# A change to a kernel

A Trainium2 kernel in raw Bass. Each change is traced through the code before it is run; then its result is given, and at the end why.

## The inputs

From the reference program:

~~~python
kernel_name = 'mk_xattn_ffn_d1_seqx_r4_a789c2'
~~~

The reference program's inputs, by name, type and shape:

~~~text
x: float32 [4, 512, 256]
ctx_1024: float32 [4, 512, 256]
L0_xattn_Wq: float32 [256, 256]
L0_xattn_bq: float32 [256]
L0_xattn_Wo: float32 [256, 256]
L0_xattn_bo: float32 [256]
L0_ffn_gate_w: float32 [8, 256]
L0_ffn_gate_b: float32 [8]
L0_ffn_w1: float32 [8, 256, 352]
L0_ffn_b1: float32 [8, 352]
L0_ffn_w3: float32 [8, 256, 352]
L0_ffn_b3: float32 [8, 352]
L0_ffn_w2: float32 [8, 352, 256]
L0_ffn_b2: float32 [8, 256]
L0_ffn_sw1: float32 [256, 352]
L0_ffn_sb1: float32 [352]
L0_ffn_sw3: float32 [256, 352]
L0_ffn_sb3: float32 [352]
L0_ffn_sw2: float32 [352, 256]
L0_ffn_sb2: float32 [256]
~~~

## The kernel

This version passes the check below. Parts that the changes do not touch are left out, as marked.

~~~python
from contextlib import ExitStack
import concourse.bass as bass
from concourse import mybir
ALU = mybir.AluOpType
ACT = mybir.ActivationFunctionType
AX_X = mybir.AxisListType.X
F32 = mybir.dt.float32
BF16 = mybir.dt.bfloat16
I32 = mybir.dt.int32
P = 128
EPS = 1e-5
TOP_K = 2
def xattn_moe_kernel(nc, x, ctx_in, wq, bq, wo, bo, gate_wt, gate_b, w1, b1, w3, b3, w2, b2,
                     sw1, sb1, sw3, sb3, sw2, sb2, out):
    B, S, D = x.shape
    T = B * S
    NT = T // P
    TB = S // P
    DK = 16
    H = D // DK
    GH = 4
    NG = H // GH
    KC = D // P
    E, _, F = w1.shape
    FC = -(-F // P)
    FL = F - (FC - 1) * P
    MAX_BLOCKS = (T * TOP_K + E * (P - 1)) // P
    assert S == 512 and D == 256 and H == 16 and FL % 32 == 0 and FL < P
    SCALE = float(DK) ** -0.5
# ... lines 30 to 37 stand in the diff
        def sb(name, shape, dt=F32):
            return stack.enter_context(nc.sbuf_tensor(name, shape, dt))
        def sem(name):
            return stack.enter_context(nc.semaphore(name))
        xres = sb("xres", [P, NT, D])
        xn = sb("xn", [P, NT, D])
# ... lines 44 to 47 left out
        ident = sb("ident", [P, P])
        ident_b = sb("ident_b", [P, P], BF16)
        stats = sb("stats", [P, TB, 6])
        mv = sb("mv", [P, TB, 2])
        var = sb("var", [P, TB])
        lnv = sb("lnv", [P, TB])
        y0 = sb("y0", [P, TB])
        newt = sb("newt", [P, TB])
        rstd = sb("rstd", [P, TB])
# ... lines 57 to 65 left out
        sb13_sb = sb("sb13_sb", [P, FC, 2])
        gw_sb = sb("gw_sb", [P, KC, E])
        gb_sb = sb("gb_sb", [P, E])
        W13_N, W2_N, B13_N = E * KC * 2 * F, E * FC * D, E * 2 * F
        QK_N, V_N, PR_N, VG_N = NG * GH * S // 2, NT * D, 8 * S, 2 * TB * GH * 32
        arena = sb("arena", [P, max(W13_N + W2_N + B13_N, 2 * QK_N + V_N + PR_N + VG_N)])
# ... lines 72 to 78 stand in the diff
        v_grp = arena[:, o:o + VG_N].rearrange("p (r j h d) -> p r j h d", r=2, j=TB, h=GH)
        w13_sb = arena[:, 0:W13_N].rearrange("p (e k f) -> p e k f", e=E, k=KC)
        w2_sb = arena[:, W13_N:W13_N + W2_N].rearrange("p (e c d) -> p e c d", e=E, c=FC)
        b13_sb = arena[:, W13_N + W2_N:W13_N + W2_N + B13_N].rearrange("p (e f) -> p e f", e=E)
        PB = [("cst", 2 * TB * D), ("xT", KC * S), ("cT", KC * S), ("kf", KC * S), ("qf", KC * S),
              ("qparts", 3 * KC * S // 2), ("kparts", 3 * KC * S // 2)]
        FB = [("x2T", KC * T), ("lgT", S), ("sa", 2 * S), ("sz", 2 * S), ("shT", FC * S)]
# ... lines 86 to 89 left out
        def carve(parts):
            at, got = 0, {}
# ... lines 92 to 103 left out
        x2T = fb["x2T"].rearrange("p (k t) -> p k t", k=KC)
        lgT = fb["lgT"]
        sh_a = fb["sa"].rearrange("p (r s) -> p r s", r=2)
        sh_z = fb["sz"].rearrange("p (r s) -> p r s", r=2)
        sh_hT = fb["shT"].rearrange("p (c s) -> p c s", c=FC)
# ... lines 109 to 143 left out
        ps = stack.enter_context(nc.psum_tensor("ps", [P, 8, 512], F32))
# ... lines 145 to 151 left out
        s_ew = sem("s_ew")
        s_x = [sem(f"s_x{b}") for b in range(B)]
        s_c = [sem(f"s_c{r}") for r in range(2)]
# ... lines 155 to 160 stand in the diff
        s_cTp = sem("s_cTp")
        s_xTp = sem("s_xTp")
        s_cT = sem("s_cT")
# ... lines 164 to 172 left out
        s_kd = sem("s_kd")
        s_qd = sem("s_qd")
        s_st = [sem(f"s_st{g}") for g in range(NG)]
        s_mrow = [sem(f"s_mrow{g}") for g in range(NG)]
        s_ones = sem("s_ones")
        s_rp = sem("s_rp")
        s_rc = sem("s_rc")
# ... lines 180 to 182 left out
        s_exp = sem("s_exp")
        s_pv = sem("s_pv")
        s_pvc = sem("s_pvc")
        s_vg = sem("s_vg")
        s_norm = sem("s_norm")
        s_gTp = sem("s_gTp")
        s_gT = sem("s_gT")
        s_gp = sem("s_gp")
        s_ge = sem("s_ge")
        s_glp = sem("s_glp")
        s_gl = sem("s_gl")
# ... lines 194 to 200 left out
        s_a1 = sem("s_a1")
        s_z1 = sem("s_z1")
        s_h1 = sem("s_h1")
        s_dn1 = sem("s_dn1")
        s_y1 = sem("s_y1")
# ... lines 206 to 220 left out
        def loop(eng, lo, hi, body):
            with eng.Fori(lo, hi) as i:
                body(i)
        def pairs(eng, n, body):
# ... lines 225 to 230 stand in the diff
        def ring_base(b):
            return PRE + PER + (PER + TB) * (b - 1) if not isinstance(b, int) or b else PRE
        def step_units(g, with_wo, with_s1, with_m):
            units = []
            for t in range(TB):
                if t == 1 and with_m:
                    units.append(("m", 0))
                if with_s1:
# ... lines 239 to 245 left out
        def batch_units(b):
            at, offs = 0, []
# ... lines 248 to 251 left out
        def bank_of(b, k):
            return (ring_base(b if isinstance(b, int) and b == 0 else 1) + k) % 3
        RING_END = ring_base(B - 1) + batch_units(B - 1)[1]
        block = stack.enter_context(nc.Block())
        @block.sync
        def _(sp):
            sp.dma_start(wq_sb[:, :, :], wq.rearrange("(k p) e -> p k e", p=P)).then_inc(s_wq, 16)
            sp.dma_start(bq_sb[:, :], bq.rearrange("(k p) -> p k", p=P)).then_inc(s_bq, 16)
            sp.wait_ge(s_const, 3)
            def load(b, r, n):
# ... lines 262 to 269 stand in the diff
                if b < 2:
                    load(b, b, 0)
                sp.dma_start(xres[:, TB * b:TB * b + TB, :], x_v[b]).then_inc(s_x[b], 16)
            for g in range(NG):
                for j in range(GH):
                    h = GH * g + j
                    sp.dma_start(wo_sb[32 * j:32 * j + DK, g, :], wo[DK * h:DK * h + DK, :]).then_inc(s_wo, 16)
            sp.dma_start(wo_sb[DK:DK + 1, 0, :], bo.rearrange("(a d) -> a d", a=1)).then_inc(s_wo, 16)
# ... lines 278 to 280 left out
            sp.dma_start(sw2_sb[0:FL, FC - 1, :], sw2[(FC - 1) * P:F, :]).then_inc(s_sw, 16)
            sp.dma_start(sw2_sb[FL:FL + 1, FC - 1, :], sb2.rearrange("(a d) -> a d", a=1)).then_inc(s_sw, 16)
            for n, bias in enumerate((sb1, sb3)):
                sp.dma_start(sb13_sb[:, 0:FC - 1, n], bias[0:(FC - 1) * P].rearrange("(c p) -> p c", p=P)).then_inc(s_sw, 16)
                sp.dma_start(sb13_sb[0:FL, FC - 1, n:n + 1], bias[(FC - 1) * P:F].rearrange("(p a) -> p a", a=1)).then_inc(s_sw, 16)
            sp.dma_start(gw_sb[:, :, :], gate_wt.rearrange("(k p) e -> p k e", p=P)).then_inc(s_sw, 16)
            sp.dma_start(gb_sb[:, :], gate_b.rearrange("(a e) -> a e", a=1).to_broadcast([P, E])).then_inc(s_sw, 16)
            sp.dma_start(xs_dram.rearrange("(n p) d -> p n d", p=P),
                         zrow[:, :].rearrange("p (a d) -> p a d", a=1).to_broadcast([P, MAX_BLOCKS, D])).then_inc(s_zero, 16)
# ... lines 290 to 317 stand in the diff
                _, _, _ = kinds(b, 0)
                last = isinstance(b, int) and b == B - 1
                for g in range(NG):
# ... lines 321 to 330 left out
            sp.wait_ge(s_vg, NG * B)
# ... lines 332 to 335 left out
            sp.dma_start(w2_sb[0:FL, :, FC - 1, :], w2[:, (FC - 1) * P:F, :].rearrange("e p d -> p e d")).then_inc(s_ew, 16)
            sp.dma_start(w2_sb[FL:FL + 1, :, FC - 1, :], b2.rearrange("(a e) d -> a e d", a=1)).then_inc(s_ew, 16)
            for n, bias in enumerate((b1, b3)):
                sp.dma_start(b13_sb[:, :, n * F:n * F + F],
                             bias.rearrange("(a e) f -> a e f", a=1).to_broadcast([P, E, F])).then_inc(s_ew, 16)
            sp.wait_ge(s_scat, 16 * TOP_K * NT)
# ... lines 342 to 359 left out
            for j in range(NT):
                sp.wait_ge(s_fin, j + 1)
                sp.dma_start(out_v[j], xres[:, j, :]).then_inc(s_out, 16)
            sp.wait_ge(s_out, 16 * NT)
        @block.gpsimd
        def _(pool):
            chain = [0]
            def link(ins):
                chain[0] += 1
                ins.then_inc(s_pool, 1)
                pool.wait_ge(s_pool, chain[0])
# ... lines 371 to 382 left out
            pool.iota(iota_e[:, :], [[1, E]], base=-E, channel_multiplier=0,
                      allow_small_or_imprecise_dtypes=True).then_inc(s_const, 1)
            pool.iota(iota_n[:, :], [[1, MAX_BLOCKS]], base=0, channel_multiplier=0,
                      allow_small_or_imprecise_dtypes=True).then_inc(s_const, 1)
            pool.iota(iota_c[:, :], [[P, NT]], base=0, channel_multiplier=0,
                      allow_small_or_imprecise_dtypes=True).then_inc(s_const, 1)
            link(pool.memset(tB[:, :, :], 0.0))
            pool.memset(tB[:, :, DK:DK + 1], 1.0).then_inc(s_const, 1)
# ... lines 391 to 397 stand in the diff
                pool.wait_ge(s_vp, 2 * b + 4)
                pool.tensor_tensor(kf[:, :, :], kf[:, :, :], kparts[:, 0, :, :], ALU.subtract).then_inc(s_pool, 1)
                pool.wait_ge(s_pool, 6 + 3 * b)
# ... lines 401 to 404 left out
                split(b)
            def v_group(b, g):
                i = NG * b + g
# ... lines 408 to 414 stand in the diff
            pool.wait_ge(s_route, 1)
            pool.wait_ge(s_zero, 16)
            for j in range(NT):
                for k in range(TOP_K):
                    pool.indirect_dma_start(
                        out=xs_dram, out_offset=bass.IndirectOffsetOnAxis(ap=slot[:, k, j:j + 1], axis=0),
# ... lines 421 to 423 left out
            for j in range(NT):
                if j >= 4:
                    pool.wait_ge(s_fin, j - 3)
                for k in range(TOP_K):
                    pool.indirect_dma_start(
                        out=gath[:, j % 4, k, :], out_offset=None, in_=os_dram,
                        in_offset=bass.IndirectOffsetOnAxis(ap=slot[:, k, j:j + 1], axis=0)).then_inc(s_g[j % 4], 16)
        @block.scalar
        def _(act):
            for s, n in ((s_cT, 2), (s_xT, 2), (s_kf, 2), (s_qf, 2), (s_exp, 2), (s_gT, 2), (s_ge, 1),
                         (s_xbe, 1), (s_h, 2), (s_hT, 1)):
                act.sem_inc(s, n)
            act.wait_ge(s_bq, 16)
            act.activation(bqs_sb[:, :], bq_sb[:, :], ACT.Copy, scale=SCALE).then_inc(s_act, 1)
            def rstd_guess(n):
                act.wait_ge(s_var, n + 1)
# ... lines 440 to 446 stand in the diff
                    act.wait_ge(s_cTp, 2 * b + c + 1)
                    act.activation(cT[:, c, :], ps[:, 2 + c, :], ACT.Copy).then_inc(s_cT, 1)
                act.wait_ge(s_qp, 2 * b + 2)
                for c in range(KC):
                    act.wait_ge(s_xTp, 2 * b + c + 1)
                    act.activation(xT[:, c, :], ps[:, c, :], ACT.Copy).then_inc(s_xT, 1)
# ... lines 453 to 463 left out
            loop(act, 0, B, evac)
            def exps(i):
                for t in range(TB):
                    act.wait_ge(s_pv, TB * i + t + 1)
                    for q in range(2):
                        act.wait_ge(s_s2, 2 * TB * i + 2 * t + q + 1)
                        r = 4 * (t % 2) + 2 * q
# ... lines 471 to 485 stand in the diff
            def shared(b):
                def first(c):
                    n = FC * b + c
                    rows = P if c < FC - 1 else FL
                    act.wait_ge(s_up1, n + 1)
                    act.activation(sh_a[0:rows, c % 2, :], ps[0:rows, 2 * (c % 2), :], ACT.Identity,
                                   bias=sb13_sb[0:rows, c, 0:1]).then_inc(s_a1, 1)
                def silu(c):
                    n = FC * b + c
                    rows = P if c < FC - 1 else FL
                    act.wait_ge(s_z1, n + 1)
                    if c == 0:
                        act.wait_ge(s_dn1, 4 * b + 4)
                    act.activation(sh_hT[0:rows, c, :], sh_z[0:rows, c % 2, :], ACT.Silu).then_inc(s_h1, 1)
                first(0)
                first(1)
                silu(0)
                first(2)
                silu(1)
                silu(2)
            loop(act, 0, B, shared)
            def x_evac(n, par):
                act.wait_ge(s_xbp, n + 3)
                act.wait_ge(s_up, n + 1)
                act.activation(xbT[:, par, :, :], ps[:, 0, 0:D].rearrange("p (k s) -> p k s", k=KC),
                               ACT.Copy).then_inc(s_xbe, 1)
# ... lines 512 to 515 left out
            def h_evac(n, par):
# ... lines 517 to 520 left out
                act.activation(e_hT[0:FL, par, FC - 1, :], ps[0:FL, 5, (FC - 1) * P:FC * P], ACT.Copy).then_inc(s_hT, 1)
# ... lines 522 to 532 left out
                h_evac(n, n % 2)
        @block.vector
# ... lines 535 to 586 stand in the diff
                dve.wait_ge(s_dve, c0 + 2)
                dve.tensor_copy(qparts[:, 1, :, :], qf[:, :, :]).then_inc(s_dve, 1)
                dve.wait_ge(s_dve, c0 + 3)
                dve.tensor_tensor(qparts[:, 2, :, :], qf[:, :, :], qparts[:, 1, :, :], ALU.subtract).then_inc(s_qs, 1)
            loop(dve, 0, B, project)
            at[0] += 3 * B
            STEP = GH * TB + 1 + 3
            A0 = at[0]
            def scores_tile(n, bank, u, par):
                dve.wait_ge(s_rp, n + 1)
                dve.tensor_reduce(nmax[:, par, u:u + 1], ps[:, BR + bank, :], AX_X, ALU.max, negate=True).then_inc(s_rc, 1)
            def max_parts(n, par, last_unit, c0):
                dve.wait_ge(s_rc, 3 + last_unit + 1)
                dve.wait_ge(s_rp, last_unit + 1)
                dve.tensor_copy(mparts[:, 0, :], nmax[:, par, :]).then_inc(s_dve, 1)
                dve.wait_ge(s_dve, c0 + 1)
                dve.tensor_tensor(mparts[:, 1, :], nmax[:, par, :], mparts[:, 0, :], ALU.subtract).then_inc(s_mp, 1)
            def max_rows(n, bank, after):
                dve.wait_ge(s_rp, n + 1)
# ... lines 606 to 622 stand in the diff
            dve.wait_ge(s_const, 11)
            for n in range(2):
                for u in range(GH * TB):
                    k = n * (GH * TB + 1) + u
                    scores_tile(k, k % 3, u, n)
                if n == 0:
                    max_parts(0, 0, GH * TB - 1, A0)
                    m_unit = GH * TB
                    max_rows(m_unit, m_unit % 3, lambda: None)
                    dve.wait_ge(s_mT, 1)
                    dve.sem_inc(s_rc, 1)
            max_parts(1, 1, PRE - 1, A0 + 1)
            A1 = A0 + 2
            def steps(b):
                offs, total = batch_units(b)
                rb = ring_base(b)
                for g in range(NG):
                    i = NG * b + g
                    with_wo, with_s1, with_m = kinds(b, g)
# ... lines 642 to 666 stand in the diff
            steps(0)
            loop(dve, 1, B - 1, steps)
            steps(B - 1)
            normalise(NG * B - 1, NG - 1, A1 + 3 * (NG * B) - 4)
            for j in range(TB):
# ... lines 672 to 688 stand in the diff
                dve.wait_ge(s_dve, c[0])
            def over_e(v):
                return v.rearrange("p (j a) -> p j a", a=1).to_broadcast([P, NT, E])
            def over_j(v):
                return v.rearrange("p (a e) -> p a e", a=1).to_broadcast([P, NT, E])
# ... lines 694 to 700 left out
            for k in range(TOP_K):
                link(dve.reduce_max(rt1[:, :], bia[:, :, :], axis=AX_X))
                link(dve.tensor_tensor(cand[:, :, :], bia[:, :, :], over_e(rt1[:, :]), ALU.is_equal))
                link(dve.tensor_tensor(cand[:, :, :], cand[:, :, :], over_j(iota_e[:, :]), ALU.mult))
                link(dve.tensor_reduce(rt2[:, :], cand[:, :, :], AX_X, ALU.min))
                link(dve.tensor_tensor(oneh[:, k, :, :], over_j(iota_e[:, :]), over_e(rt2[:, :]), ALU.is_equal))
                link(dve.tensor_tensor(cand[:, :, :], sco[:, :, :], oneh[:, k, :, :], ALU.mult))
                link(dve.reduce_sum(rw[:, k, :], cand[:, :, :], axis=AX_X))
                if k + 1 < TOP_K:
# ... lines 710 to 715 stand in the diff
            link(dve.memset(cum[:, 0, :], 0.0))
            for j in range(NT):
                link(dve.tensor_tensor(cum[:, j + 1, :], whole[:, j, :], cum[:, j, :], ALU.add))
            link(dve.tensor_tensor(cmpc[:, :, :],
                                   cum[:, NT, :].rearrange("p (e a) -> p e a", a=1).to_broadcast([P, E, NT]),
                                   iota_c[:, :].rearrange("p (a n) -> p a n", a=1).to_broadcast([P, E, NT]), ALU.is_gt))
# ... lines 722 to 733 left out
            link(dve.tensor_tensor(cand[:, :, :], before, cum[:, 0:NT, :], ALU.add))
            link(dve.tensor_tensor(cand[:, :, :], cand[:, :, :], over_j(off[:, :]), ALU.add))
            for k in range(TOP_K):
# ... lines 737 to 761 stand in the diff
            dve.wait_ge(s_ew, 16 * (3 * E + 4))
            def blocks(n, par):
                ex = dve.value_load(blk[0:1, bass.ds(n, 1)], min_val=0, max_val=E - 1)
                dve.wait_ge(s_up, n + 3)
                dve.tensor_tensor(e_a[:, :], ps[:, 1 + 2 * par, 0:F], b13_sb[:, ex, 0:F], ALU.add).then_inc(s_dve, 1)
                dve.tensor_tensor(e_c[:, :], ps[:, 2 + 2 * par, 0:F], b13_sb[:, ex, F:2 * F], ALU.add).then_inc(s_upc, 1)
                dve.wait_ge(s_dve, A3 + 1 + n)
                dve.wait_ge(s_upc, n + 3)
                dve.wait_ge(s_h, n + 1)
                dve.tensor_tensor(e_z[:, par, :], e_a[:, :], e_c[:, :], ALU.mult).then_inc(s_z, 1)
# ... lines 772 to 786 left out
            for j in range(NT):
                dve.wait_ge(s_g[j % 4], 32 * (j // 4) + 32)
                dve.scalar_tensor_tensor(xres[:, j, :], gath[:, j % 4, 0, :], rw[:, 0, j:j + 1], xres[:, j, :],
                                         ALU.mult, ALU.add).then_inc(s_dve, 1)
                dve.wait_ge(s_dve, A4 + j + 1)
                dve.scalar_tensor_tensor(xres[:, j, :], gath[:, j % 4, 1, :], rw[:, 1, j:j + 1], xres[:, j, :],
                                         ALU.mult, ALU.add).then_inc(s_fin, 1)
        @block.tensor
        def _(pe):
            for s, n in ((s_kp, 2), (s_qp, 2), (s_vp, 2), (s_pv, 2), (s_glp, 1), (s_dn1, 4), (s_xbp, 2),
                         (s_up, 2), (s_hp, 2), (s_o, 2)):
                pe.sem_inc(s, n)
            pe.wait_ge(s_const, 11)
            pe.wait_ge(s_wq, 16)
            def project(b, par, r):
# ... lines 802 to 807 left out
                pe.wait_ge(s_xn, b + 1)
                pe.wait_ge(s_xT, 2 * b + 2)
                for c in range(KC):
                    for j in range(TB):
                        ins = pe.transpose(ps[:, c, P * j:P * j + P], xn_tile(b, j, c), ident[:, :])
                    ins.then_inc(s_xTp, 1)
# ... lines 814 to 834 left out
            def xn_tile(b, j, c):
                return xn[:, TB * b + j, P * c:P * c + P]
# ... lines 837 to 839 left out
            pe.wait_ge(s_qf, 2 + 2 * B)
            pe.wait_ge(s_ones, 3)
# ... lines 842 to 848 stand in the diff
                pe.wait_ge(s_mp, i + 1)
                pe.transpose(ps[0:2 * GH * TB, BR + bank, 0:P // 2].bitcast(BF16),
                             mparts[:, :, :].rearrange("p a b -> p (a b)"), ident_b[:, :]).then_inc(s_rp, 1)
            def out_projection(n, bank, j):
                pe.wait_ge(s_rc, n + 1)
                for g in range(NG):
                    ins = pe.matmul(ps[:, BR + bank, 0:D], aT[:, g, P * j:P * j + P], wo_sb[:, g, :],
                                    start=(g == 0), stop=(g == NG - 1))
                ins.then_inc(s_rp, 1)
            def weighted_sum(i, g, t):
                pe.wait_ge(s_exp, 2 + 2 * TB * i + 2 * t + 2)
                if t == 0:
                    pe.wait_ge(s_pvc, i + 1)
                    pe.wait_ge(s_vg, i + 1)
                for j in range(GH):
                    ins = pe.matmul(ps[32 * j:32 * j + 32, BPV, :], v_grp[:, g % 2, t, j, :],
# ... lines 865 to 871 stand in the diff
                if n == 0:
                    maxima(GH * TB, (GH * TB) % 3, 0)
            def steps(b):
                offs, total = batch_units(b)
                rb = ring_base(b)
                for g in range(NG):
                    i = NG * b + g
                    with_wo, with_s1, with_m = kinds(b, g)
                    k = offs[g]
# ... lines 881 to 893 stand in the diff
                            k += 1
                        if with_s1:
                            for c in range(TB):
                                scores_for_max(rb + k, bank_of(b, k), (g + 2) % NG, t * TB + c)
# ... lines 898 to 902 left out
                    if g == 0 and with_wo:
                        pe.wait_ge(s_norm, NG * b)
                        for j in range(TB):
                            out_projection(rb + k, bank_of(b, k), j)
                            k += 1
            pe.wait_ge(s_wo, 16 * (H + 1))
            steps(0)
# ... lines 910 to 939 stand in the diff
                sel = selb[:, :, :].rearrange("p j e -> p (j e)")
                pe.matmul(ps[:, 4, 0:NT * E], tri[:, :], sel, start=True, stop=True)
                pe.matmul(ps[:, 4, NT * E:2 * NT * E], ones_b[:, :], sel, start=True, stop=True).then_inc(s_cnt, 1)
            def shared(b):
                def up(c):
                    n = FC * b + c
                    rows = P if c < FC - 1 else FL
                    if not (isinstance(b, int) and b == 0 and c < 2):
                        pe.wait_ge(s_z1, n - 1)
                    for half in range(2):
# ... lines 950 to 956 stand in the diff
                pe.wait_ge(s_h1, FC * b + FC)
                pe.wait_ge(s_y1, 2 * b + 1)
                for j in range(TB):
                    for c in range(FC):
                        rows = P if c < FC - 1 else FL + 1
# ... lines 962 to 972 stand in the diff
                pe.wait_ge(s_xbe, n + 1)
                for k in range(KC):
                    ins = pe.transpose(ps[:, 0, P * k:P * k + P], xb[:, par, P * k:P * k + P], ident[:, :])
# ... lines 976 to 978 left out
                for half in range(2):
# ... lines 980 to 983 left out
            def down(n, par):
# ... lines 985 to 987 left out
                for c in range(FC):
                    rows = P if c < FC - 1 else FL
# ... lines 990 to 993 left out
                for c in range(FC):
                    rows = P if c < FC - 1 else FL + 1
# ... lines 996 to 1011 left out
def kernel(**inputs):
    import numpy as _np
# ... lines 1014 to 1017 left out
    arrays, args = {}, []
    for name in _NAMES:
# ... lines 1020 to 1025 stand in the diff
    shape = inputs["x"].shape
    out = nc.dram_tensor("out_x", shape, _mybir.dt.float32, kind="ExternalOutput").ap()
    xattn_moe_kernel(nc, *args, out)
    r = _run(nc, [arrays], core_ids=[0])
    return r.results[0]["out_x"]
~~~

## The check

Each version is built for the chip and then run in the instruction-level simulator with its race detector on. The run must end, and the outputs must be finite and agree with the reference within bounds. A version can fail by a data race, a semaphore race, a deadlock, NaN or inf, wrong values, a read of memory that it has not written, or a refusal by the build. The simulator fills memory that was never written with NaN and refuses most reads of bytes that still belong to an earlier tile.

## Change 1, to the kernel above

~~~diff
--- before.py
+++ after.py
@@ -30,8 +30,8 @@
     x_v = x.rearrange("b (j p) d -> b p j d", p=P)
     ctx_v = ctx_in.rearrange("b (j p) d -> b p j d", p=P)
     out_v = out.rearrange("b (j p) d -> (b j) p d", p=P)
-    q_dram = nc.dram_tensor("q_parts", (B, NG, 3, DK, GH, S), BF16).ap()
-    k_dram = nc.dram_tensor("k_parts", (B, NG, 3, DK, GH, S), BF16).ap()
+    q_dram = nc.dram_tensor("q_parts", (B, 3 * NG, DK, GH * S), BF16).ap()
+    k_dram = nc.dram_tensor("k_parts", (B, 3 * NG, DK, GH * S), BF16).ap()
     xs_dram = nc.dram_tensor("slot_rows", (MAX_BLOCKS * P, D), F32).ap()
     os_dram = nc.dram_tensor("slot_results", (MAX_BLOCKS * P, D), F32).ap()
     with ExitStack() as stack:
@@ -72,7 +72,7 @@
         q_st = arena[:, 0:QK_N].bitcast(BF16).rearrange("p (g h s) -> p g h s", g=NG, h=GH)
         k_st = arena[:, QK_N:2 * QK_N].bitcast(BF16).rearrange("p (g h s) -> p g h s", g=NG, h=GH)
         o = 2 * QK_N
-        v_all = arena[:, o:o + V_N].rearrange("p (j h d) -> p j h d", j=NT, h=H)
+        v_all = arena[:, o:o + V_N].rearrange("p (j g d h) -> p j g d h", j=NT, g=NG, h=GH)
         o += V_N
         probs = arena[:, o:o + PR_N].rearrange("p (r s) -> p r s", r=8)
         o += PR_N
@@ -155,6 +155,7 @@
         s_dve = sem("s_dve")
         s_act = sem("s_act")
         s_pool = sem("s_pool")
+        s_ln = sem("s_ln")
         s_var = sem("s_var")
         s_y0 = sem("s_y0")
         s_xn = sem("s_xn")
@@ -225,6 +226,7 @@
             with eng.Fori(0, n // 2) as r:
                 for par in range(2):
                     body(2 * r + par, par, r)
+        SR = 7 * DK
         PRE = 2 * GH * TB + 1
         PER = NG * (GH * TB + 1)
         BR, BS2, BPV = 0, 3, 7
@@ -262,8 +264,8 @@
                 if n:
                     sp.wait_ge(s_cTp, 2 * (b - 1))
                 sp.dma_start(cst[:, r, :, :], ctx_v[b]).then_inc(s_c[r], 16)
-            sp.sem_inc(s_kd, 16 * 12)
-            sp.sem_inc(s_qd, 16 * 12)
+            sp.sem_inc(s_kd, 16)
+            sp.sem_inc(s_qd, 16)
             for r in range(2):
                 sp.sem_inc(s_os[r], 16)
             for b in range(B):
@@ -290,28 +292,35 @@
             def parts_out(b, par, r):
                 for ready, parts, dram, s in ((s_ks, kparts, k_dram, s_kd), (s_qs, qparts, q_dram, s_qd)):
                     sp.wait_ge(ready, b + 2)
-                    for part in range(3):
-                        for c in range(KC):
-                            for gg in range(2):
-                                sp.dma_start(dram[b, 2 * c + gg, part].rearrange("d h s -> h d s"),
-                                             parts[64 * gg:64 * gg + 64, part, c, :]).then_inc(s, 16)
+                    sp.dma_start(dram[b].rearrange("(n g) d (h s) -> (g d h) n s", g=NG // KC, s=S),
+                                 parts.rearrange("p t k s -> p (t k) s")).then_inc(s, 16)
+            def stacks(b, g):
+                qd, kd = (dram[b].rearrange("(t g) d s -> g t d s", g=NG)[g] for dram in (q_dram, k_dram))
+                for part in range(2):
+                    rows = slice(3 * DK * part, 3 * DK * (part + 1))
+                    sp.dma_start(q_st[rows, g, :, :].rearrange("p h s -> p (h s)"),
+                                 qd[part:part + 1].to_broadcast([3, DK, GH * S])).then_inc(s_st[g], 16)
+                    sp.dma_start(k_st[rows, g, :, :].rearrange("p h s -> p (h s)"), kd).then_inc(s_st[g], 16)
+                rows = slice(6 * DK, 7 * DK)
+                sp.dma_start(q_st[rows, g, :, :].rearrange("p h s -> p (h s)"), qd[2]).then_inc(s_st[g], 16)
+                sp.dma_start(k_st[rows, g, :, :].rearrange("p h s -> p (h s)"), kd[0]).then_inc(s_st[g], 16)
             parts_out(0, 0, 0)
-            for b in range(2, B):
-                load(b, b % 2, 1)
-                parts_out(b - 1, 0, 0)
-            parts_out(B - 1, 0, 0)
-            def stacks(b, g):
-                for dst, dram, rows in ((q_st, q_dram, (0, 0, 0, 1, 1, 2)), (k_st, k_dram, (0, 1, 2, 0, 1, 0))):
-                    for n, part in enumerate(rows):
-                        sp.dma_start(dst[DK * n:DK * n + DK, g, :, :], dram[b, g, part]).then_inc(s_st[g], 16)
-            sp.wait_ge(s_kd, 16 * 12 * (B + 1))
-            sp.wait_ge(s_qd, 16 * 12 * (B + 1))
+            load(2, 0, 1)
+            sp.wait_ge(s_ones, 3)
+            sp.wait_ge(s_kd, 32)
+            sp.wait_ge(s_qd, 32)
             for g in range(NG):
                 stacks(0, g)
+            for b in range(1, B):
+                parts_out(b, 0, 0)
+                if b + 2 < B:
+                    load(b + 2, b % 2, 1)
+            sp.wait_ge(s_kd, 16 * (B + 1))
+            sp.wait_ge(s_qd, 16 * (B + 1))
             def mrow(b, g, n):
                 sp.wait_ge(s_mT, n + 1)
                 for part in range(2):
-                    sp.dma_start(q_st[96 + part:97 + part, g, :, :],
+                    sp.dma_start(q_st[SR + part:SR + part + 1, g, :, :],
                                  mT[GH * TB * part:GH * TB * (part + 1), :]).then_inc(s_mrow[g], 16)
             mrow(0, 0, 0)
             def steps(b):
@@ -391,7 +400,7 @@
             pool.sem_inc(s_ks, 1)
             def split(b):
                 pool.wait_ge(s_kf, 2 * b + 4)
-                pool.wait_ge(s_kd, 16 * 12 * (b + 1))
+                pool.wait_ge(s_kd, 16 * (b + 1))
                 pool.wait_ge(s_pool, 4 + 3 * b)
                 pool.tensor_copy(kparts[:, 0, :, :], kf[:, :, :]).then_inc(s_pool, 1)
                 pool.wait_ge(s_pool, 5 + 3 * b)
@@ -408,7 +417,7 @@
                 if i >= 2:
                     pool.wait_ge(s_pv, TB * (i - 1) + 2)
                 pool.tensor_copy(v_grp[:, g % 2, :, :, 0:DK],
-                                 v_all[:, TB * b:TB * b + TB, GH * g:GH * g + GH, :]).then_inc(s_vg, 1)
+                                 v_all[:, TB * b:TB * b + TB, g, :, :].rearrange("p j d h -> p j h d")).then_inc(s_vg, 1)
             pool.wait_ge(s_v, 2 + 2 * B)
             for i in range(NG * B):
                 v_group(i // NG, i % NG)
@@ -440,7 +449,8 @@
                 act.activation(lnv[:, :], var[:, :], ACT.Ln).then_inc(s_act, 1)
                 act.wait_ge(s_act, n + 2)
                 act.activation(y0[:, :], lnv[:, :], ACT.Exp, scale=-0.5).then_inc(s_y0, 1)
-            loop(act, 0, B, rstd_guess)
+            for n in range(B):
+                rstd_guess(n)
             def evac(b):
                 act.wait_ge(s_kp, 2 * b + 2)
                 for c in range(KC):
@@ -471,15 +481,22 @@
                         act.activation(probs[:, r:r + 2, :], ps[:, BS2 + 2 * q:BS2 + 2 * q + 2, :],
                                        ACT.Exp).then_inc(s_exp, 1)
             act.wait_ge(s_v, 2 + 2 * B)
-            loop(act, 0, NG * B, exps)
-            loop(act, B, 2 * B, rstd_guess)
+            for i in range(NG):
+                exps(i)
+            def exps_and_guess(b):
+                for g in range(NG):
+                    exps(NG * b + g)
+                    if g == 1:
+                        rstd_guess(B - 1 + b)
+            loop(act, 1, B, exps_and_guess)
+            rstd_guess(2 * B - 1)
             def g_evac(b):
                 for c in range(KC):
                     act.wait_ge(s_gTp, 2 * b + c + 1)
-                    act.activation(x2T[:, c, bass.ds(S * b, S)], ps[:, c, :], ACT.Copy).then_inc(s_gT, 1)
+                    act.activation(x2T[:, c, bass.ds(S * b, S)], ps[:, 3 + c, :], ACT.Copy).then_inc(s_gT, 1)
                 act.wait_ge(s_gp, b + 1)
                 act.wait_ge(s_glp, b + 1)
-                act.activation(lgT[0:E, :], ps[0:E, 2, :], ACT.Copy).then_inc(s_ge, 1)
+                act.activation(lgT[0:E, :], ps[0:E, 5, :], ACT.Copy).then_inc(s_ge, 1)
             loop(act, 0, B, g_evac)
             act.wait_ge(s_lsh, 1)
             act.activation(lex[:, :, :], lsh[:, :, :], ACT.Exp).then_inc(s_lex, 1)
@@ -535,52 +552,57 @@
         def _(dve):
             for s, n in ((s_v, 2), (s_qs, 1), (s_rc, 3), (s_pvc, 1), (s_gl, 1), (s_y1, 1), (s_upc, 2), (s_oe, 2)):
                 dve.sem_inc(s, n)
-            dve.memset(k_st[96:98, :, :, :], 1.0).then_inc(s_ones, 1)
+            dve.memset(k_st[96:128, :, :, :], 1.0).then_inc(s_ones, 1)
             for r in range(2):
                 dve.memset(v_grp[:, r, :, :, DK:32], 1.0).then_inc(s_ones, 1)
             N_LN = 2 * TB + 4
-            def layer_norm(n, b, base, arrived):
-                c0 = base + N_LN * b
-                k = [0]
-                def link(ins):
-                    k[0] += 1
-                    ins.then_inc(s_dve, 1)
-                def await_chain():
-                    dve.wait_ge(s_dve, c0 + k[0])
-                arrived()
+            def norm_stats(n, b):
                 for j in range(TB):
-                    link(dve.bn_stats(stats[:, j, :], xres[:, TB * b + j, :]))
-                await_chain()
+                    dve.bn_stats(stats[:, j, :], xres[:, TB * b + j, :]).then_inc(s_ln, 1)
+            def norm_means(n):
                 for j in range(TB):
-                    ins = dve.bn_aggr(mv[:, j, :], stats[:, j, :])
-                    link(ins)
-                await_chain()
+                    dve.bn_aggr(mv[:, j, :], stats[:, j, :]).then_inc(s_ln, 1)
+            def norm_var(n):
+                dve.wait_ge(s_ln, N_LN * n + 2 * TB)
                 dve.tensor_scalar_add(var[:, :], mv[:, :, 1], EPS).then_inc(s_var, 1)
+            def norm_rstd(n):
+                c0 = N_LN * n + 2 * TB
                 dve.wait_ge(s_y0, n + 1)
                 dve.wait_ge(s_var, n + 1)
-                link(dve.tensor_tensor(newt[:, :], y0[:, :], y0[:, :], ALU.mult))
-                await_chain()
-                link(dve.tensor_tensor(newt[:, :], newt[:, :], var[:, :], ALU.mult))
-                await_chain()
-                link(dve.tensor_scalar(newt[:, :], newt[:, :], -0.5, 1.5, ALU.mult, ALU.add))
-                await_chain()
-                link(dve.tensor_tensor(rstd[:, :], newt[:, :], y0[:, :], ALU.mult))
-                await_chain()
+                dve.tensor_tensor(newt[:, :], y0[:, :], y0[:, :], ALU.mult).then_inc(s_ln, 1)
+                dve.wait_ge(s_ln, c0 + 1)
+                dve.tensor_tensor(newt[:, :], newt[:, :], var[:, :], ALU.mult).then_inc(s_ln, 1)
+                dve.wait_ge(s_ln, c0 + 2)
+                dve.tensor_scalar(newt[:, :], newt[:, :], -0.5, 1.5, ALU.mult, ALU.add).then_inc(s_ln, 1)
+                dve.wait_ge(s_ln, c0 + 3)
+                dve.tensor_tensor(rstd[:, :], newt[:, :], y0[:, :], ALU.mult).then_inc(s_ln, 1)
+            def norm_apply(n, b):
+                dve.wait_ge(s_ln, N_LN * (n + 1))
                 for j in range(TB):
                     ins = dve.tensor_scalar(xn[:, TB * b + j, :], xres[:, TB * b + j, :], mv[:, j, 0:1],
                                             rstd[:, j:j + 1], ALU.subtract, ALU.mult)
                 ins.then_inc(s_xn, 1)
+            def layer_norm(n, b):
+                norm_stats(n, b)
+                dve.wait_ge(s_ln, N_LN * n + TB)
+                norm_means(n)
+                norm_var(n)
+                norm_rstd(n)
+                norm_apply(n, b)
             for b in range(B):
-                layer_norm(b, b, 0, lambda: dve.wait_ge(s_x[b], 16))
-            at = [N_LN * B]
+                dve.wait_ge(s_x[b], 16)
+                if b:
+                    dve.wait_ge(s_xn, b)
+                layer_norm(b, b)
+            at = [0]
             def project(b):
                 for half in range(2):
                     dve.wait_ge(s_vp, 2 * b + half + 3)
-                    dve.tensor_copy(v_all[:, bass.ds(TB * b + 2 * half, 2), :, :].rearrange("p j h d -> p (j h d)"),
+                    dve.tensor_copy(v_all[:, bass.ds(TB * b + 2 * half, 2), :, :, :].rearrange("p j g d h -> p (j g d h)"),
                                     ps[:, 2 + half, :]).then_inc(s_v, 1)
-                c0 = N_LN * B + 3 * b
+                c0 = 3 * b
                 dve.wait_ge(s_qf, 2 * b + 4)
-                dve.wait_ge(s_qd, 16 * 12 * (b + 1))
+                dve.wait_ge(s_qd, 16 * (b + 1))
                 dve.tensor_copy(qparts[:, 0, :, :], qf[:, :, :]).then_inc(s_dve, 1)
                 dve.wait_ge(s_dve, c0 + 1)
                 dve.tensor_tensor(qf[:, :, :], qf[:, :, :], qparts[:, 0, :, :], ALU.subtract).then_inc(s_dve, 1)
@@ -606,17 +628,25 @@
                 after()
                 dve.tensor_copy(mT[:, :], ps[0:2 * GH * TB, BR + bank, 0:P // 2].bitcast(BF16)).then_inc(s_mT, 1)
                 dve.wait_ge(s_mT, 1)
-            def normalise(i, g, c0):
+            def outputs_copy(i):
                 dve.wait_ge(s_pv, 2 + TB * i + TB)
                 dve.transpose(tA[:, :, :].rearrange("p a b -> p (a b)"), ps[:, BPV, :]).then_inc(s_pvc, 1)
+            def outputs_rsum(i, c0):
                 dve.wait_ge(s_pvc, i + 2)
                 dve.reciprocal(rsum[:, :], tA[:, :, DK]).then_inc(s_dve, 1)
+            def outputs_scale(i, c0):
                 dve.wait_ge(s_dve, c0 + 1)
                 dve.tensor_tensor(tB[:, :, 0:DK], tA[:, :, 0:DK],
                                   rsum[:, :].rearrange("p (a b) -> p a b", b=1).to_broadcast([P, S // 32, DK]),
                                   ALU.mult).then_inc(s_dve, 1)
+            def outputs_back(i, g, c0):
                 dve.wait_ge(s_dve, c0 + 2)
                 dve.transpose(aT[:, g, :], tB[:, :, :].rearrange("p a b -> p (a b)")).then_inc(s_norm, 1)
+            def normalise(i, g, c0):
+                outputs_copy(i)
+                outputs_rsum(i, c0)
+                outputs_scale(i, c0)
+                outputs_back(i, g, c0)
             def x_one(n, bank, tile, k):
                 dve.wait_ge(s_rp, n + 1)
                 dve.tensor_tensor(xres[:, tile, :], ps[:, BR + bank, 0:D], xres[:, tile, :], ALU.add).then_inc(s_rc, 1)
@@ -642,25 +672,46 @@
                     units = step_units(g, with_wo, with_s1, with_m)
                     c0 = A1 + 3 * i - 2 if with_m else A1 + 3 * i - 3
                     first_step = isinstance(i, int) and i == 0
-                    normed = False
+                    if not first_step and not with_s1:
+                        normalise(i - 1, (g - 1) % NG, c0)
                     for k, (kind, u) in enumerate(units):
                         n = rb + offs[g] + k
                         bank = bank_of(b, offs[g] + k)
-                        if not first_step and not normed and (k == TB or not with_s1):
-                            normalise(i - 1, (g - 1) % NG, c0)
-                            normed = True
                         if kind == "s1":
                             if u == 0:
                                 dve.wait_ge(s_mp, i + 1)
+                            if g == 1 and with_wo and u == 10:
+                                dve.wait_ge(s_ln, N_LN * (B - 1 + b) + TB)
                             scores_tile(n, bank, u, g % 2)
+                            if u == 4 and not first_step:
+                                outputs_copy(i - 1)
+                            if u == 5 and not first_step:
+                                outputs_rsum(i - 1, c0)
+                            if u == 6 and not first_step:
+                                outputs_scale(i - 1, c0)
+                            if u == 7 and not first_step:
+                                outputs_back(i - 1, (g - 1) % NG, c0)
+                            if g == 1 and with_wo:
+                                if u == 0:
+                                    dve.wait_ge(s_rc, rb + offs[1] + 3)
+                                    norm_stats(B - 1 + b, b - 1)
+                                if u == 10:
+                                    norm_means(B - 1 + b)
+                                if u == 11:
+                                    norm_var(B - 1 + b)
+                            if g == 2 and u == 8 and with_wo:
+                                norm_rstd(B - 1 + b)
+                            if g == 2 and u == 9 and with_wo:
+                                norm_apply(B - 1 + b, b - 1)
                         elif kind == "m":
                             max_rows(n, bank, lambda: dve.wait_ge(s_mrow[g], 32 * (b + 1)))
                             dve.wait_ge(s_mT, i + 2)
                             dve.sem_inc(s_rc, 1)
                         else:
                             x_one(n, bank, TB * (b - 1) + u, k)
-                    if not first_step and not normed:
-                        normalise(i - 1, (g - 1) % NG, c0)
+                    if g == 2 and with_wo and not with_s1:
+                        norm_rstd(B - 1 + b)
+                        norm_apply(B - 1 + b, b - 1)
                     if with_s1:
                         s1_last = max(k for k, (kind, u) in enumerate(units) if kind == "s1")
                         max_parts(i + 2, g % 2, rb + offs[g] + s1_last, c0 + 2)
@@ -672,17 +723,32 @@
                 x_one(RING_END + j, (bank_of(1, 0) + (RING_END - ring_base(1)) + j) % 3, TB * (B - 1) + j, j)
             A2 = A1 + 3 * NG * B - 4 + 2
             dve.wait_ge(s_rc, 3 + RING_END + TB)
-            dve.wait_ge(s_xTp, 2 * B)
-            for b in range(B):
-                layer_norm(B + b, b, A2, lambda: None)
-            c = [A2 + N_LN * B]
+            layer_norm(2 * B - 1, B - 1)
+            c = [A2]
             def logits(b):
                 dve.wait_ge(s_glp, b + 2)
                 dve.tensor_copy(lg[:, bass.ds(TB * b, TB), :],
-                                ps[:, 3, 0:TB * E].rearrange("p (j e) -> p j e", j=TB)).then_inc(s_gl, 1)
+                                ps[:, 6, 0:TB * E].rearrange("p (j e) -> p j e", j=TB)).then_inc(s_gl, 1)
             loop(dve, 0, B, logits)
             dve.wait_ge(s_gl, 1 + B)
             dve.wait_ge(s_sw, 16 * 11)
+            def shared(b):
+                for c in range(FC):
+                    n = FC * b + c
+                    rows = P if c < FC - 1 else FL
+                    dve.wait_ge(s_a1, n + 1)
+                    if not isinstance(b, int) or n >= 2:
+                        dve.wait_ge(s_h1, n - 1)
+                    dve.scalar_tensor_tensor(sh_z[0:rows, c % 2, :], ps[0:rows, 2 * (c % 2) + 1, :],
+                                             sb13_sb[0:rows, c, 1:2], sh_a[0:rows, c % 2, :],
+                                             ALU.add, ALU.mult).then_inc(s_z1, 1)
+                for j in range(TB):
+                    dve.wait_ge(s_dn1, 4 * b + j + 5)
+                    if j % 2 == 1:
+                        tile = TB * b + j - 1
+                        dve.tensor_tensor(xres[:, bass.ds(tile, 2), :],
+                                          ps[:, 6 + j // 2, :].rearrange("p (j d) -> p j d", j=2),
+                                          xres[:, bass.ds(tile, 2), :], ALU.add).then_inc(s_y1, 1)
             def link(ins):
                 c[0] += 1
                 ins.then_inc(s_dve, 1)
@@ -710,6 +776,8 @@
                     link(dve.scalar_tensor_tensor(bia[:, :, :], oneh[:, k, :, :], -3.0e38, bia[:, :, :],
                                                   ALU.mult, ALU.add))
             dve.tensor_tensor(selb[:, :, :], oneh[:, 0, :, :], oneh[:, 1, :, :], ALU.add).then_inc(s_sel, 1)
+            link(dve.memset(sh_hT[96:128, FC - 1, :], 1.0))
+            shared(0)
             dve.wait_ge(s_cnt, 1)
             before = ps[:, 4, 0:NT * E].rearrange("p (j e) -> p j e", j=NT)
             whole = ps[:, 4, NT * E:2 * NT * E].rearrange("p (j e) -> p j e", j=NT)
@@ -737,25 +805,7 @@
                 link(dve.tensor_tensor(lsh[:, :, :], cand[:, :, :], oneh[:, k, :, :], ALU.mult))
                 link(dve.reduce_sum(slotf[:, k, :], lsh[:, :, :], axis=AX_X))
             dve.tensor_copy(slot[:, :, :], slotf[:, :, :]).then_inc(s_route, 1)
-            link(dve.memset(sh_hT[96:128, FC - 1, :], 1.0))
-            def shared(b):
-                for c in range(FC):
-                    n = FC * b + c
-                    rows = P if c < FC - 1 else FL
-                    dve.wait_ge(s_a1, n + 1)
-                    if not isinstance(n, int):
-                        dve.wait_ge(s_h1, n - 1) if c >= 2 else None
-                    dve.scalar_tensor_tensor(sh_z[0:rows, c % 2, :], ps[0:rows, 2 * (c % 2) + 1, :],
-                                             sb13_sb[0:rows, c, 1:2], sh_a[0:rows, c % 2, :],
-                                             ALU.add, ALU.mult).then_inc(s_z1, 1)
-                for j in range(TB):
-                    dve.wait_ge(s_dn1, 4 * b + j + 5)
-                    if j % 2 == 1:
-                        tile = TB * b + j - 1
-                        dve.tensor_tensor(xres[:, bass.ds(tile, 2), :],
-                                          ps[:, 6 + j // 2, :].rearrange("p (j d) -> p j d", j=2),
-                                          xres[:, bass.ds(tile, 2), :], ALU.add).then_inc(s_y1, 1)
-            loop(dve, 0, B, shared)
+            loop(dve, 1, B, shared)
             dve.wait_ge(s_up1, FC * B)
             link(dve.memset(e_hT[96:128, :, FC - 1, :], 1.0))
             A3 = c[0]
@@ -842,7 +892,7 @@
             def scores_for_max(n, bank, slot_, u):
                 j, c = u // TB, u % TB
                 pe.wait_ge(s_rc, n + 1)
-                pe.matmul(ps[:, BR + bank, :], q_st[0:96, slot_, j, P * c:P * c + P], k_st[0:96, slot_, j, :],
+                pe.matmul(ps[:, BR + bank, :], q_st[0:SR, slot_, j, P * c:P * c + P], k_st[0:SR, slot_, j, :],
                           start=True, stop=True).then_inc(s_rp, 1)
             def maxima(n, bank, i):
                 pe.wait_ge(s_rc, n + 1)
@@ -865,7 +915,7 @@
                                     probs[:, 4 * (t % 2) + j, :], start=(t == 0), stop=(t == TB - 1))
                 ins.then_inc(s_pv, 1)
             for n in range(2):
-                pe.wait_ge(s_st[n], 16 * 12)
+                pe.wait_ge(s_st[n], 16 * 6)
                 for u in range(GH * TB):
                     k = n * (GH * TB + 1) + u
                     scores_for_max(k, k % 3, n, u)
@@ -881,13 +931,13 @@
                     pe.wait_ge(s_mrow[g], 32 * (b + 1))
                     if with_s1:
                         b2_ = b if g + 2 < NG else b + 1
-                        pe.wait_ge(s_st[(g + 2) % NG], 16 * 12 * (b2_ + 1))
+                        pe.wait_ge(s_st[(g + 2) % NG], 16 * 6 * (b2_ + 1))
                     for t in range(TB):
                         for q in range(2):
                             pe.wait_ge(s_exp, 2 * TB * i + 2 * t + q + 1)
                             for j in (2 * q, 2 * q + 1):
-                                ins = pe.matmul(ps[:, BS2 + j, :], k_st[0:98, g, j, P * t:P * t + P],
-                                                q_st[0:98, g, j, :], start=True, stop=True)
+                                ins = pe.matmul(ps[:, BS2 + j, :], k_st[0:SR + 2, g, j, P * t:P * t + P],
+                                                q_st[0:SR + 2, g, j, :], start=True, stop=True)
                             ins.then_inc(s_s2, 1)
                         if t == 1 and with_m:
                             maxima(rb + k, bank_of(b, k), i + 1)
@@ -910,30 +960,31 @@
             loop(pe, 1, B - 1, steps)
             steps(B - 1)
             weighted_sum(NG * B - 1, NG - 1, TB - 1)
-            pe.wait_ge(s_norm, NG * B)
-            for j in range(TB):
-                out_projection(RING_END + j, (bank_of(1, 0) + (RING_END - ring_base(1)) + j) % 3, j)
-            pe.wait_ge(s_rc, 3 + RING_END + TB)
+            pe.wait_ge(s_exp, 2 + 2 * TB * NG * B)
             pe.wait_ge(s_sw, 16 * 11)
             def router(b):
                 pe.wait_ge(s_xn, B + b + 1)
                 pe.wait_ge(s_gT, 2 * b + 2)
                 for c in range(KC):
                     for j in range(TB):
-                        ins = pe.transpose(ps[:, c, P * j:P * j + P], xn_tile(b, j, c), ident[:, :])
+                        ins = pe.transpose(ps[:, 3 + c, P * j:P * j + P], xn_tile(b, j, c), ident[:, :])
                     ins.then_inc(s_gTp, 1)
                 pe.wait_ge(s_gT, 2 * b + 4)
                 pe.wait_ge(s_ge, b + 1)
                 for k in range(KC):
-                    ins = pe.matmul(ps[0:E, 2, :], gw_sb[:, k, :], x2T[:, k, S * b:S * b + S],
+                    ins = pe.matmul(ps[0:E, 5, :], gw_sb[:, k, :], x2T[:, k, bass.ds(S * b, S)],
                                     start=(k == 0), stop=(k == KC - 1))
                 ins.then_inc(s_gp, 1)
                 pe.wait_ge(s_ge, b + 2)
                 pe.wait_ge(s_gl, b + 1)
                 for j in range(TB):
-                    ins = pe.transpose(ps[:, 3, E * j:E * j + E], lgT[0:E, P * j:P * j + P], ident[0:E, 0:E])
+                    ins = pe.transpose(ps[:, 6, E * j:E * j + E], lgT[0:E, P * j:P * j + P], ident[0:E, 0:E])
                 ins.then_inc(s_glp, 1)
-            for b in range(B):
+            router(0)
+            pe.wait_ge(s_norm, NG * B)
+            for j in range(TB):
+                out_projection(RING_END + j, (bank_of(1, 0) + (RING_END - ring_base(1)) + j) % 3, j)
+            for b in range(1, B):
                 router(b)
             def counts():
                 pe.wait_ge(s_sel, 1)
@@ -950,7 +1001,7 @@
                         for k in range(KC):
                             ins = pe.matmul(ps[0:rows, 2 * (c % 2) + half, :],
                                             sw13_sb[:, k, F * half + P * c:F * half + P * c + rows],
-                                            x2T[:, k, S * b:S * b + S], start=(k == 0), stop=(k == KC - 1))
+                                            x2T[:, k, bass.ds(S * b, S)], start=(k == 0), stop=(k == KC - 1))
                     ins.then_inc(s_up1, 1)
                 for c in range(FC):
                     up(c)
@@ -962,11 +1013,14 @@
                         ins = pe.matmul(ps[:, 6 + j // 2, D * (j % 2):D * (j % 2) + D], sh_hT[0:rows, c, P * j:P * j + P],
                                         sw2_sb[0:rows, c, :], start=(c == 0), stop=(c == FC - 1))
                     ins.then_inc(s_dn1, 1)
+            pe.wait_ge(s_rc, 3 + RING_END + TB)
+            pe.wait_ge(s_gl, 1 + B)
+            shared(0)
             counts()
-            for b in range(B):
-                shared(b)
+            loop(pe, 1, B, shared)
             pe.wait_ge(s_ew, 16 * (3 * E + 4))
             pe.wait_ge(s_y1, 1 + 2 * B)
+            pe.wait_ge(s_z1, FC * B)
             def up(n, par, r):
                 ex = pe.value_load(blk[0:1, bass.ds(n, 1)], min_val=0, max_val=E - 1)
                 pe.wait_ge(s_xb[par], 16 * r + 16)
@@ -1020,6 +1074,8 @@
         a = _np.asarray(inputs[name])
         if name == "L0_ffn_gate_w":
             a = a.T
+        if name in ("L0_xattn_Wq", "L0_xattn_bq"):
+            a = _np.swapaxes(a.reshape(a.shape[:-1] + (4, 4, 16)), -1, -2).reshape(a.shape)
         a = _np.ascontiguousarray(a)
         arrays[f"in_{name}"] = a
         args.append(nc.dram_tensor(f"in_{name}", a.shape, _mybir.dt.from_np(a.dtype), kind="ExternalInput").ap())
~~~

### Trace

1. Hunks in diff order.
 - `q_dram`, `k_dram` become (B, 3·NG, DK, GH·S).
 - `v_all` becomes `(j g d h)`.
 - Semaphore `s_ln` is new, and `SR = 112`.
 - `s_kd`, `s_qd` are seeded with 16. `parts_out` is one DMA per tensor. `stacks` is six DMAs per group, and loads and stacks are reordered on SP. The maxima rows move to 112 and 113.
 - Pool: `s_kd` wait, and the `v_grp` copy order.
 - ACT: `rstd_guess` is unrolled. Second-norm guesses enter the exps loop, with the last one after it. `g_evac` uses banks 3, 4, 5.
 - DVE: `k_st[96:128]` memset, the norm split into pieces on `s_ln`, `normalise` split into four, norms inside `steps`, logits from bank 6, `shared(0)` before the counts.
 - PE: K of 112 and 114, `s_st` counts of 6, `router(0)` ahead of the last out-projection, `shared` looped.
 - Host: columns of Wq and bq permuted.

2. Does the scratch layout address the right group? Partition of `parts` is 64·gg + 4·d + h under the permuted Wq. In `"(n g) d (h s) -> (g d h) n s"` with g=2, h steps S, d steps 4S and g steps 64S, so the 128 rows run at one uniform step S. Index n = t·KC + k, and 2n + g = 4t + (2k + g), which is part t of group 2k+g. `stacks` reads `"(t g) d s -> g t d s"` with g=NG, the same numbering. The addresses agree.

3. Are the seven products complete? Query rows 0–47 hold part 0 three times, 48–95 part 1 three times, 96–111 part 2. Key rows hold parts 0,1,2, then 0,1,2, then 0. That gives q0k0, q0k1, q0k2, q1k0, q1k1, q1k2, q2k0, all six earlier products plus one small term. Six DMAs of 16 make 96 per group, matching `16 * 6`. Source [3, 16, 2048] and destination [48, 2048] have equal element counts; whether the builder accepts the unequal ranks is not printed.

4. Could the ones memset destroy key rows 96–111? SP has `sp.wait_ge(s_ones, 3)` before `stacks(0, g)`, and DVE increments `s_ones` exactly three times, the memset among them. Rows 112 and 113 stay 1.0 and the matmul stops at 114. Closed by that wait.

5. `s_kd` counts: seed 16, then 16 per batch. Pool's split for batch b waits 16(b+1), which is the completion of batch b−1. SP waits 32 before stacking batch 0 and 16(B+1) after all. `load(b + 2, b % 2, 1)` waits `s_cTp` for 2(b+1), the transposes of the slot's former tenant. These agree.

6. `s_ln` counts: per norm 4 + 4 + 4 = 12 = `N_LN`. Within norm n the waits are 12n+4, 12n+8, c0+1 to c0+3, and 12(n+1). With these off `s_dve`, `at = [0]` and `c = [A2]` drop the old norm terms. `project` keeps three increments per batch, so `c0 = 3 * b` holds.

7. Can the norms in `steps` stall the attention? At b=1, g=1, u=0 DVE waits `s_rc` for rb+offs[1]+3, its own earlier increments including the `x_one` of batch 0. `norm_var(B)` comes at u=11, in PE's trip t=2. ACT waits for it only after `exps(NG*b + 1)` is done, and PE's trip t=2 needs ring space from DVE rather than anything later from ACT. `norm_rstd` at g=2, u=8 needs `s_y0`, which ACT issues before the exps of g=2. The same holds for b=B−1, where g=2 has no s1 units and the norm runs after the units. No cycle shows here.

8. `outputs_copy(i-1)` now follows tile u=4. It waits for the last weighted sum of i−1, whose place on PE lies in omitted lines (898 to 902). If it is issued in trip t=0, it precedes u=4. Nothing printed contradicts that.

9. Now the tail on ACT. The in-step guesses cover n = B−1+b for b = 1..B−1, which is n = B..2B−2. Then comes `rstd_guess(2*B - 1)`, and only after it `loop(act, 0, B, g_evac)`. The guess opens with `act.wait_ge(s_var, n + 1)`, that is `s_var` ≥ 2B. By the end of `steps`, DVE has run B first norms and B−1 second norms, so `s_var` stands at 2B−1. The missing increment comes from `layer_norm(2 * B - 1, B - 1)`.

10. What must DVE pass first? In order: `normalise(NG * B - 1, ...)`, the four `x_one(RING_END + j, ...)`, then `dve.wait_ge(s_rc, 3 + RING_END + TB)`, then that norm. Each `x_one` has `dve.wait_ge(s_rp, n + 1)` with n = RING_END + j. The increment is the one at the end of `out_projection(RING_END + j, ...)` on PE.

11. Where does PE issue it? The new order is `weighted_sum(...)`, the `s_exp` wait, `router(0)`, `pe.wait_ge(s_norm, NG * B)`, then `out_projection` for RING_END + j. Inside `router(0)`: `s_xn` ≥ B+1 is met in step (1, 2); `s_gT` ≥ 2 is met by the seed `(s_gT, 2)`; eight transposes give `s_gTp` = 2. Next is `pe.wait_ge(s_gT, 2 * b + 4)`, that is 4. The seed gives 2; the other two come from the ACT copies in `g_evac(0)`.

12. Is there another route to 4? The printed increments of `s_gT` are the seed and `g_evac` alone. ACT's queue is strict FIFO by the Trainium skill's PSUM page, and its waits are taken in program order, so `g_evac(0)` cannot pass the blocked guess. The cycle is closed: PE in `router(0)` waits for ACT's `g_evac(0)`; ACT waits for `s_var` = 2B; DVE waits for `s_rp` = RING_END+1; PE's out-projection stands behind `router(0)`. No timing avoids it. In the old order out-projection preceded every router, which broke this loop.

13. Remaining places, briefly. Router banks 3–6 are free of scores after the `s_exp` wait, and the ring keeps banks 0–2. `shared(0)` on PE follows waits on `s_rc` and `s_gl`, so banks 0–3 and 6 are drained. `counts` writes bank 4, last read by `g_evac`, covered through the `s_gl` chain. `x2T` shares its space through omitted carve lines, so an overlap with attention buffers cannot be judged.

14. Weighing: the circular wait of step 12 is met on every schedule, for any B the code supports. The rank mismatch of the stacking DMA is only a possible build refusal. The forecast is that the run stops with PE, ACT and DVE waiting on each other at the end of attention.

Verdict before the run: it deadlocks (chance of passing: 3 in 100).

### Result

The version deadlocked.

~~~text
DeadlockException: Deadlock detected!
simulate(): machine quiescent with 20 timeline(s) still parked — deadlock:
  core 0 I-1107: parked on SemWait { wait: SyncWait { sync_type: semaphore, id: 117, ant_name: Some("s_var"), wait_mode: sem_ge_imm, wait_value: Some(8), wait_reg: None }, receive_overhead_ns: 8 }
  core 0 I-2377: parked on SemWait { wait: SyncWait { sync_type: semaphore, id: 143, ant_name: Some("s_rp"), wait_mode: sem_ge_imm, wait_value: Some(285), wait_reg: None }, receive_overhead_ns: 7 }
[cut]
~~~

## Trying a fix

Step 12 found it: `s_var` at 8 is ACT in `rstd_guess(2 * B - 1)`, and `s_rp` at 285 is DVE in `x_one(RING_END, ...)`; the message is cut before PE. Running `g_evac(0)` ahead of that guess breaks the cycle and keeps `router(0)` early.

~~~diff
--- before.py
+++ after.py
@@ -490,5 +490,4 @@
                         rstd_guess(B - 1 + b)
             loop(act, 1, B, exps_and_guess)
-            rstd_guess(2 * B - 1)
             def g_evac(b):
                 for c in range(KC):
@@ -498,5 +497,7 @@
                 act.wait_ge(s_glp, b + 1)
                 act.activation(lgT[0:E, :], ps[0:E, 5, :], ACT.Copy).then_inc(s_ge, 1)
-            loop(act, 0, B, g_evac)
+            g_evac(0)
+            rstd_guess(2 * B - 1)
+            loop(act, 1, B, g_evac)
             act.wait_ge(s_lsh, 1)
             act.activation(lex[:, :, :], lsh[:, :, :], ACT.Exp).then_inc(s_lex, 1)
~~~

`g_evac(0)` needs only `router(0)`, whose `s_ge` and `s_gl` waits are met by seeds and that evacuation. PE then reaches the out-projections, DVE the last norm, and ACT the guess before `router(1)`. No count changes. The risk is the tail that never ran: `shared(0)` ahead of `counts`, and the `x2T` write into carved space, whose layout is left out. Its printed waits look complete, so a pass is likely. Chance of passing: 82 in 100.

The patched version passed the check.

The run confirms that the reordered ACT queue lets the tail finish, `shared(0)` ahead of `counts` included (not run on a chip). The patch cures the fault and takes back no part of the change: it only places `g_evac(0)` ahead of the last guess, and `router(0)` stays ahead of the last out-projections. It gives up no freedom, since that guess needs the out-projections, which stand behind `router(0)`, and `router(0)` needs all of `g_evac(0)`. The new order puts the guess before `g_evac(1)` on ACT, not before `router(1)` on PE: PE may start the transposes of `router(1)` while the guess still waits. The printed lines show no second place to mend.

## Why change 1 failed

Each queue takes its waits in program order: the code shows the order, and the Trainium skill's PSUM page states strict FIFO for ScalarE and VectorE. A wait therefore also needs everything ahead of its answer in the answering queue.

Before the change, `out_projection` stood ahead of every router, so the guess ahead of `g_evac` was harmless. The same semaphore waits would hang a chip (not run).

The trace in hindsight. Steps 9 to 12 decided it, and they hold. The first run settles the rank doubt of step 3, since the kernel was built and simulated. Step 8 rested on left-out lines for the place of the last weighted sum, and step 13 left the `x2T` overlap open for the same reason; the patched version shows no failure from either. Step 7 did not ask whether the `s_rc` wait, placed after the u=0 tile's own increment, can be met by that increment; the patched version keeps the wait there and passed.

To carry over. When work on one engine is moved ahead of other work, follow each wait inside it to the engine that answers, and check that nothing earlier in that engine's queue depends, directly or through other engines, on the work now placed behind.
